# A change to a kernel

A Trainium2 kernel in raw Bass. Each change is traced through the code before it is run; then its result is given, and at the end why.

## The inputs

From the reference program:

~~~python
kernel_name = 'mk_prb_d1_jaxref_r4_c800f6'
_drawn_inputs = setup_inputs
def setup_inputs(seed: int=0):
    np.random.seed(seed)
    _w = jnp.asarray
    def _L0_attn_setup():
        import jax, jax.numpy as jnp
        import numpy as np
        B, S, D = (2, 512, 256)
        N_HEADS, N_KV_HEADS = (16, 4)
        HEAD_DIM = D // N_HEADS
        KV_GROUPS = N_HEADS // N_KV_HEADS
        ROPE_BASE = 10000.0
        def _apply_rope(t, cos, sin):
            t1, t2 = jnp.split(t, 2, axis=-1)
            return jnp.concatenate([t1 * cos - t2 * sin, t1 * sin + t2 * cos], axis=-1)
        key = jax.random.key(seed)
        ks = jax.random.split(key, 5)
        s = 0.02
        return {'x': jax.random.normal(ks[0], (B, S, D), dtype=jnp.float32), 'wq': jax.random.normal(ks[1], (D, D), dtype=jnp.float32) * s, 'wk': jax.random.normal(ks[2], (D, N_KV_HEADS * HEAD_DIM), dtype=jnp.float32) * s, 'wv': jax.random.normal(ks[3], (D, N_KV_HEADS * HEAD_DIM), dtype=jnp.float32) * s, 'wo': jax.random.normal(ks[4], (D, D), dtype=jnp.float32) * s}
    _L0_attn_in = _L0_attn_setup()
    def _L0_ffn_setup():
        import jax, jax.numpy as jnp
        import numpy as np
        B, N, D = (4, 512, 256)
        SPARSITY = 0.01
        key = jax.random.key(seed)
        k1, k2, k3 = jax.random.split(key, 3)
        x = jax.random.normal(k1, (B, N, D), dtype=jnp.float32)
        spatial = jax.random.normal(k2, (D, D), dtype=jnp.float32) * 0.02
        freq = jnp.fft.fft(spatial, axis=-1)
        k = int(D * SPARSITY)
        mag = jnp.abs(freq)
        kth = jax.lax.top_k(mag, k)[0][:, -1:]
        w_sparse = jnp.where(mag >= kth, freq, 0.0 + 0j)
        bias = jax.random.normal(k3, (D,), dtype=jnp.float32) * 0.01
        return {'x': x, 'w_freq_real': jnp.real(w_sparse).astype(jnp.float32), 'w_freq_imag': jnp.imag(w_sparse).astype(jnp.float32), 'bias': bias}
    _L0_ffn_in = _L0_ffn_setup()
    _d = {'L0_attn_x': _L0_attn_in['x'], 'L0_attn_wq': _L0_attn_in['wq'], 'L0_attn_wk': _L0_attn_in['wk'], 'L0_attn_wv': _L0_attn_in['wv'], 'L0_attn_wo': _L0_attn_in['wo'], 'L0_ffn_w_freq_real': _L0_ffn_in['w_freq_real'], 'L0_ffn_w_freq_imag': _L0_ffn_in['w_freq_imag'], 'L0_ffn_bias': _L0_ffn_in['bias']}
    _x0 = _d['L0_attn_x']
    _d['L0_attn_x'] = jax.random.normal(jax.random.fold_in(jax.random.key(seed), 1), (2, 2048, 256), dtype=_x0.dtype)
    del _x0
    return _d
def setup_inputs(seed=0):
    import zlib
    import numpy as np
    out = dict(_drawn_inputs(seed))
    spreads = {}
    factors = {'L0_attn_wq': 8.0,
     'L0_attn_wk': 8.0,
     'L0_attn_wv': 8.0,
     'L0_attn_wo': 8.0,
     'L0_ffn_bias': 27.383}
    for name, (base, spread) in spreads.items():
        noise = np.random.default_rng([zlib.crc32(name.encode()), seed]).standard_normal(out[name].shape)
        drawn = base * np.exp(spread * noise) if base else spread * noise
        out[name] = jnp.asarray(drawn.astype(out[name].dtype))
    for name, factor in factors.items():
        out[name] = (out[name] * factor).astype(out[name].dtype)
    return out
~~~

## The kernel

This version passes the check below. Parts that the changes do not touch are left out, as marked.

~~~python
import concourse.bass as bass
from concourse import mybir
from contextlib import ExitStack
def attention_fourier_block(nc, x, wq, wk, wv, wo, w_re, w_im, bias, dft, rope, out):
    fp32 = mybir.dt.float32
    bf16 = mybir.dt.bfloat16
    f32r = mybir.dt.float32r
    ALU = mybir.AluOpType
    ACT = mybir.ActivationFunctionType
    AX = mybir.AxisListType
    P = 128
    NB, SEQ, D = x.shape
    KV = 4
# ... lines 14 to 19 left out
    CH = 512
    CT = CH // P
    NJ = SEQ // CH
    CHUNKS = NB * NJ
    STEPS = CHUNKS * KV
    BTILES = SEQ // P
    ROWS = 3 * HD
    FULL = ROWS + 2
    HALF = 64
    KS = NJ + 2
    XS = 4
    OS = 6
    TWO = OS * CH // D
# ... lines 33 to 35 left out
    LAG = 2
    DEEP = 3
    VW = HD + 1
# ... lines 39 to 45 stand in the diff
    BY_HALF = (0, 2, 1, 3)
    USES = (4, 4, 2, 2)
    PART_ROWS = (0, 0, 1)
# ... lines 49 to 51 left out
    scratch = nc.dram_tensor("parts_scratch", [CHUNKS, 2, D + KD, CH], fp32, kind="Internal").ap()
# ... lines 53 to 68 left out
    UNITS = [units(n // KV % NJ) for n in range(STEPS)]
# ... lines 70 to 77 left out
        return n, g - BEGIN[n]
    A_USES, LAST_OF = [], []
    for n in range(STEPS):
# ... lines 81 to 88 stand in the diff
        since = at - late
        if since < 4:
            return None
# ... lines 92 to 94 left out
    def schedule():
        pe, act, dve, pool, dma = [], 0.0, 0.0, [], []
        now, mode, half = 0.0, "", [0.0, 0.0]
        ring = [0.0] * len(OPENING)
# ... lines 99 to 113 stand in the diff
                for cc in range(CHUNKS - 1) for h in range(2) for kind, i in (("e", 0), ("e2", 0), ("e3", 0), ("e3", 1))]
        normed = {}
        on_at = {}
# ... lines 117 to 119 left out
        def add_pool(ready, rank, job):
            nonlocal asked
            asked += 1
            pool_jobs.append((ready, rank, asked, job))
        def run_pool(until):
            nonlocal pool_free
            while pool_jobs:
                at = max(pool_free, min(e[0] for e in pool_jobs))
# ... lines 128 to 133 left out
                pool_free = at + took
# ... lines 135 to 161 left out
        def issue_dma(ready, job):
# ... lines 163 to 166 left out
            sp_free = start + count * (0.62 if job[0] in ("shift", "store") else 0.45)
# ... lines 168 to 180 left out
            elif job[0] == "out":
                outs[job[1], job[2]] = landed
                if job[2] == 1 and job[1] + NJ < CHUNKS:
                    waiting_x.append((landed, job[1] + NJ))
# ... lines 185 to 190 left out
        def run_dma():
# ... lines 192 to 201 left out
            for e in list(waiting_x):
                if e[0] <= now:
                    waiting_x.remove(e)
# ... lines 205 to 350 left out
        def do_stage():
            job = stage.pop(0)
            took = {"t": 0.45, "qk": 1.75, "v": 1.0}[job[0]]
            stage.insert(0, job)
            ready = stage_ready()
            stage.pop(0)
            end = full("full", took, ready)
            pe.append(job)
            if job[0] == "t":
                take(job, on_act(end, 0.53))
                if job[2] == 1:
                    xnT_at[job[1]] = act + 0.1
            elif job[0] == "qk":
# ... lines 364 to 370 stand in the diff
                take(job, on_act(end, 0.32))
        def do_back():
            job = back[0]
# ... lines 374 to 385 left out
            else:
                end = full("full", 1.8, ready)
                take(job, on_act(end, 0.32, adds.get((cc, h - 1, job[3]) if h else (cc - 1, 1, job[3]), 0.0)))
                e3_at[cc, h, job[3]] = end
                for k, e in enumerate(pool_jobs):
# ... lines 391 to 397 stand in the diff
            for t in range(2):
                add_pool(0.0, 2.0, ("ones", slot, t))
        while next_v < TOTAL or back or ahead < CT:
            if late is None and next_a == len(A_USES) and not stage and not back:
# ... lines 402 to 430 left out
            else:
                first = min(ready.values())
                assert first < big, (ready, next_b, next_v, next_a, stage[:1], back[:1])
# ... lines 434 to 441 left out
        run_pool(now)
        return pe, pool, dma, bank, seq_a, late
    PE_ORDER, POOL_ORDER, DMA_ORDER, BANK, SEQ_A, LATE = schedule()
# ... lines 445 to 450 stand in the diff
            n, u = where(job[1])
            if u == 0:
# ... lines 453 to 459 left out
        elif job[0] not in ("a", "x3"):
# ... lines 461 to 465 left out
    def back_job(e):
        return SEQ_A.index(("e", e // 2, e % 2))
# ... lines 468 to 474 left out
    with ctx:
# ... lines 476 to 483 left out
        k_st = sb("k_st", [P, KS, KV, CH], f32r)
# ... lines 485 to 501 left out
        sin_sb = sb("sin_sb", [P, SEQ], fp32)
# ... lines 503 to 509 left out
        ident = sb("ident", [P, P], fp32)
# ... lines 511 to 517 left out
        bn = sb("bn", [P, CHUNKS * CT, 6], fp32)
        stat = sb("stat", [P, CHUNKS * CT, 2], fp32)
        var = sb("var", [P, CHUNKS * CT], fp32)
        std = sb("std", [P, CHUNKS * CT], fp32)
        rstd = sb("rstd", [P, CHUNKS * CT], fp32)
        tmp = sb("tmp", [P, CHUNKS * CT], fp32)
        tmp2 = sb("tmp2", [P, CHUNKS * CT], fp32)
        pmax = sb("pmax", [P, R, CT, NJ], fp32)
# ... lines 526 to 528 left out
        rl = sb("rl", [P, 2, NH], fp32)
        psA = pb("psA", [P, 4, 512], fp32)
        psS = pb("psS", [P, RING, 512], fp32)
# ... lines 532 to 538 stand in the diff
            "psO_zeroed",
            "bank_full", "bank_free", "a_full", "a_free", "pv_done", "o_copied", "diag_masked",
            "smax_ready", "spart_ready", "spartT_ready", "shift_in_0", "shift_in_1",
            "rl_ready", "o_normed", "out_ready", "out_stored",
            "end_turned", "end_rl", "end_normed", "end_back", "end_copied", "end_full", "end_added")}
        x_in = [sem(f"x_in{c}") for c in range(NJ)]
        stored = (S["stored_0"], S["stored_1"])
        q_in = [sem(f"q_in{n}") for n in range(2 * KV)]
        k_in = [sem(f"k_in{cc}") for cc in range(CHUNKS)]
# ... lines 548 to 559 left out
        def slot_of(cc):
            return cc % KS
        def q_loads(n):
            return n // (2 * KV) + (0 if n % (2 * KV) in (2, 3) else 1)
        def xt(cc, i):
            return cc % NJ * CT + i
        def key_slot(n, tile):
# ... lines 567 to 573 stand in the diff
            return sum(4 for k in range(m % 2, m, 2))
        def diags_upto(g):
            return sum(1 for k in range(g) if diag_of(k) is not None)
# ... lines 577 to 582 left out
        def _(sp):
            def store(m):
                if m in FIRST:
                    sp.wait_ge(S["first_parts"], 2 * FIRST.index(m) + 2)
                else:
                    sp.wait_ge(S["parts_done"], 2 * turned_by_pool(m) + 2)
                cc = m // 3
                w = KV if m % 3 == 0 else 2 * KV
                at = D if m % 3 == 0 else (m % 3 - 1) * P
                for half in range(2):
                    for part in range(2):
                        rows = scratch[cc, part, at:at + w * HD, :].rearrange("(h m n) s -> m h n s", m=2, n=N8)
# ... lines 595 to 601 stand in the diff
                    for row, part in enumerate(KEY_ROWS):
                        sp.dma_start(k_st[t * HALF + row * HD:t * HALF + (row + 1) * HD, slot_of(cc), :, :].bitcast(fp32),
                                     scratch[cc, part, D:D + KD, :].rearrange("(g d) s -> d g s", g=KV)).then_inc(k_in[cc], 16)
            def load_q(n, t):
                cc, g = n // KV, n % KV
                m = 3 * cc + 1 + t
                sp.wait_ge(stored[m % 2], 16 * (stores_before(m) + 4))
                if n >= 2 * KV:
                    sp.wait_ge(S["pv_done"], BEGIN[n - 2 * KV + 1])
                at = slice(t * P + 2 * g * HD, t * P + 2 * (g + 1) * HD)
                for row, part in enumerate(PART_ROWS):
                    sp.dma_start(q_st[t * HALF + row * HD:t * HALF + (row + 1) * HD, n % (2 * KV), :, :].bitcast(fp32),
                                 scratch[cc, part, at, :].rearrange("(h d) s -> d h s", d=HD)).then_inc(q_in[n % (2 * KV)], 16)
            def load_first_q(t, rest):
                m = 1 + t
                sp.wait_ge(stored[m % 2], 16 * (stores_before(m) + 4))
                steps = slice(1, KV) if rest else slice(0, 1)
                at = slice(t * P + 2 * HD, (t + 1) * P) if rest else slice(t * P, t * P + 2 * HD)
                for row, part in enumerate(PART_ROWS):
                    sp.dma_start(q_st[t * HALF + row * HD:t * HALF + (row + 1) * HD, steps, :, :].rearrange("d g r s -> d (g r) s").bitcast(fp32),
                                 scratch[0, part, at, :].rearrange("(h d) s -> d h s", d=HD)).then_inc(q_in[1 if rest else 0], 16)
            def load_shift(n):
                sp.wait_ge(S["spartT_ready"], n + 1)
                for t in range(2):
                    rows = q_st[t * HALF + ROWS:t * HALF + FULL, n % (2 * KV), :, :].bitcast(fp32)
                    rows = rows.rearrange("o r (i k s) -> o (r i) k s", i=CT, k=CT)
                    for k in range(CT):
                        sp.dma_start(rows[:, :, k, :], spartT[32 * k + 16 * t:32 * k + 16 * (t + 1), n % 2, :]).then_inc(shift_in[n % 2], 16)
            def store_out(cc, h):
                sp.wait_ge(S["out_ready"], CT * cc + 2 * h + 2)
                sp.dma_start(out_v[:, CT * cc + 2 * h:CT * cc + 2 * h + 2, :], x_sb[:, xt(cc, 2 * h):xt(cc, 2 * h) + 2, :]).then_inc(S["out_stored"], 16)
            for m in range(2):
                sp.dma_start(rope_sb[:, m, 0:CT, :], rope[m, 0:CH, :].rearrange("(t p) n -> p t n", p=P)).then_inc(S["rope_in"], 16)
            for i in range(CT):
                sp.dma_start(x_sb[:, i:i + 1, :], x_v[:, i:i + 1, :]).then_inc(x_in[0], 16)
            sp.dma_start(wq_raw, wq.rearrange("(c p) n -> p c n", p=P)).then_inc(S["wqk_in"], 16)
            sp.dma_start(wk_raw, wk.rearrange("(c p) n -> p c n", p=P)).then_inc(S["wqk_in"], 16)
            sp.dma_start(wf[:, 0], w_re.rearrange("(c p) n -> p c n", p=P)).then_inc(S["dft_in"], 16)
            sp.dma_start(wf[:, 1], w_im.rearrange("(c p) n -> p c n", p=P)).then_inc(S["dft_in"], 16)
            sp.dma_start(dft_sb, dft.rearrange("m (c p) n -> p m c n", p=P)).then_inc(S["dft_in"], 16)
            for m in range(2):
                sp.dma_start(rope_sb[:, m, CT:BTILES, :], rope[m, CH:SEQ, :].rearrange("(p t) n -> p t n", p=P)).then_inc(S["rest_in"], 16)
            sp.dma_start(w_sb[:, :, VC0:VC0 + KD], wv.rearrange("(c p) n -> p c n", p=P)).then_inc(S["wv_in"], 16)
            for c in range(1, NJ):
                sp.dma_start(x_sb[:, c * CT:(c + 1) * CT, :], x_v[:, c * CT:(c + 1) * CT, :]).then_inc(x_in[c], 16)
            sp.dma_start(bias_sb[:, :], bias.rearrange("(a n) -> a n", a=1).broadcast_to([P, D])).then_inc(S["bias_in"], 16)
            sp.dma_start(wo_sb[:, :, :], wo.rearrange("(c p) n -> p c n", p=P)).then_inc(S["wo_in"], 16)
            sp.dma_start(x_two, x_v[:, BTILES:BTILES + TWO, :]).then_inc(S["x_two_in"], 16)
            sp.dma_start(x_last, x_v[:, BTILES + TWO:2 * BTILES, :]).then_inc(S["x_two_in"], 16)
            store(0)
# ... lines 652 to 658 stand in the diff
                if job[0] == "shift":
                    load_shift(job[1])
                elif job[0] == "store":
                    store(job[1])
# ... lines 663 to 669 left out
                else:
                    cc = job[1]
                    sp.wait_ge(S["out_stored"], 32 * (cc - NJ + 1))
                    sp.dma_start(x_sb[:, xt(cc, 0):xt(cc, CT), :], x_v[:, CT * cc:CT * (cc + 1), :]).then_inc(x_in[cc % NJ], 16)
            for t in range(CT):
                sp.wait_ge(S["end_added"], t + 1)
                at = CT * (CHUNKS - 1) + t
                sp.dma_start(out_v[:, at:at + 1, :], x_sb[:, xt(CHUNKS - 1, t):xt(CHUNKS - 1, t) + 1, :]).then_inc(S["out_stored"], 16)
            sp.wait_ge(S["out_stored"], 32 * (CHUNKS - 1) + 16 * CT)
        @block.gpsimd
        def _(pool):
            def half(t):
# ... lines 682 to 688 stand in the diff
                                    pattern=[[-1, P]], channel_multiplier=1).then_inc(S["ident_ready"], 1)
            nc.gpsimd.memset(mask_l[:, :, :], 0.0).then_inc(S["const_ready"], 1)
            nc.gpsimd.memset(mask_r[:, :, :], 0.0).then_inc(S["const_ready"], 1)
            nc.gpsimd.memset(v_sb[:, :, :, :], 0.0).then_inc(S["const_ready"], 1)
            pool.wait_ge(S["const_ready"], 3)
            nc.gpsimd.memset(v_sb[:, :, :, HD:HD + 1], 1.0).then_inc(S["const_ready"], 1)
            pool.wait_ge(S["const_ready"], 4)
            for t in range(2):
                made = 4 + 6 * t
                nc.gpsimd.affine_select(out=mask_l[half(t), 0, :], in_=mask_l[half(t), 0, :], compare_op=ALU.not_equal, fill=1.0, base=0,
                                        pattern=[[-1, P]], channel_multiplier=1).then_inc(S["const_ready"], 1)
                nc.gpsimd.affine_select(out=mask_l[half(t), 1, 0:P - 1], in_=mask_l[half(t), 1, 0:P - 1], compare_op=ALU.not_equal, fill=1.0, base=HALF,
                                        pattern=[[-1, P - 1]], channel_multiplier=1).then_inc(S["const_ready"], 1)
                for h in range(2):
                    nc.gpsimd.affine_select(out=mask_r[half(t), h, :], in_=mask_r[half(t), h, :], compare_op=ALU.is_ge, fill=NEG, base=0,
                                            pattern=[[-1, HALF]], channel_multiplier=1).then_inc(S["const_ready"], 1)
                pool.wait_ge(S["const_ready"], made + 4)
                nc.gpsimd.affine_select(out=mask_l[half(t), 1, 0:HALF], in_=mask_l[half(t), 1, 0:HALF], compare_op=ALU.not_equal, fill=1.0, base=-(HALF - 1),
                                        pattern=[[0, HALF]], channel_multiplier=1).then_inc(S["const_ready"], 1)
                nc.gpsimd.affine_select(out=mask_r[half(t), 1, :], in_=mask_r[half(t), 1, :], compare_op=ALU.not_equal, fill=NEG, base=-(HALF - 1),
                                        pattern=[[0, HALF]], channel_multiplier=1).then_inc(S["const_ready"], 1)
                pool.wait_ge(S["const_ready"], made + 6)
            def normalise(cc):
                pool.wait_ge(x_in[cc % NJ], 16 * (cc // NJ + (CT if cc % NJ == 0 else 1)))
# ... lines 713 to 727 left out
            def rotate(m, s):
                span = slice(m // 3 % NJ * CH, (m // 3 % NJ + 1) * CH)
                base, made = 4 * turned_by_pool(m), 2 * turned_by_pool(m)
                other = parts[:, m % 2, 1, :].bitcast(fp32)
                if s == 0:
                    pool.wait_ge(S["bank_free"], BANK["qk", m] + 1)
                    if made > 0:
                        pool.wait_ge(S["parts_done"], made)
                    nc.gpsimd.tensor_tensor(turn[:, :], qc[:, m % 2, :], cos_sb[:, span], ALU.mult).then_inc(S["turn_done"], 1)
                elif s == 1:
                    pool.wait_ge(S["turn_done"], base + 1)
                    pool.wait_ge(stored[m % 2], 16 * stores_before(m))
                    nc.gpsimd.tensor_tensor(other[0:HALF, :], qc[HALF:P, m % 2, :], sin_sb[HALF:P, span], ALU.mult).then_inc(S["turn_done"], 1)
                    pool.wait_ge(S["turn_done"], base + 2)
                elif s == 2:
                    pool.wait_ge(S["turn_done"], base + 2)
                    nc.gpsimd.tensor_tensor(other[HALF:P, :], qc[0:HALF, m % 2, :], sin_sb[0:HALF, span], ALU.mult).then_inc(S["turn_done"], 1)
                    pool.wait_ge(S["turn_done"], base + 3)
                elif s == 3:
                    pool.wait_ge(S["turn_done"], base + 3)
                    nc.gpsimd.tensor_tensor(turn[:, :], turn[:, :], other, ALU.add).then_inc(S["turn_done"], 1)
                elif s == 4:
                    pool.wait_ge(S["turn_done"], base + 4)
                    nc.gpsimd.tensor_copy(parts[:, m % 2, 0, :], turn[:, :]).then_inc(S["parts_done"], 1)
                else:
                    pool.wait_ge(S["parts_done"], made + 1)
                    nc.gpsimd.tensor_tensor(parts[:, m % 2, 1, :], turn[:, :], parts[:, m % 2, 0, :].bitcast(fp32), ALU.subtract).then_inc(S["parts_done"], 1)
# ... lines 755 to 768 left out
            def done_by(job, masks, adds, biases):
                if job[0] == "mask":
                    return S["diag_masked"], masks
                if job[0] == "add":
                    return S["out_ready"], adds
                if job[0] == "bias":
                    return S["bias_added"], biases
# ... lines 776 to 782 stand in the diff
            pool.wait_ge(S["xn_first"], CT)
            repeat = rope_sb[:, :, CT:BTILES, :].rearrange("p m t (o n) -> p m t o n", o=1)
            nc.gpsimd.tensor_copy(rep_cos, repeat[:, 0].broadcast_to([P, BTILES - CT, P // N8, N8])).then_inc(S["rest_ready"], 1)
            for to, span in ((rep_sin, slice(0, 2 * CT)), (rep_sin_rest, slice(2 * CT, 3 * CT))):
                source = repeat[:, 1, span].broadcast_to([P, span.stop - span.start, P // N8 // 2, N8])
# ... lines 788 to 801 stand in the diff
                    masks += 1
                elif job[0] == "add":
                    add_out(job[1], job[2], job[3])
                    adds += 1
                elif job[0] == "bias":
                    add_bias(job[1])
                    biases += 1
                elif job[0] == "n":
                    normalise(job[1])
                elif job[0] == "ones":
                    ones_rows(job[1], job[2])
                else:
                    rotate(job[1], job[2])
                before = job
        @block.scalar
        def _(act):
            def tables(m, k):
                act.wait_ge(S["bank_full"], BANK["rope", m, k] + 1)
                bank = psS[:, BANK["rope", m, k] % RING, :]
                to = (cos_sb, sin_sb)[m]
                if k == 0:
                    nc.scalar.activation(to[:, 0:CH], bank, ACT.Copy).then_inc(S["bank_free"], 1)
                else:
                    rest = to[:, CH:SEQ].rearrange("p (s t) -> p t s", t=BTILES - CT)[:, (k - 1) * CT:k * CT, :]
                    bank = bank.rearrange("p (t s) -> p t s", t=CT)
                    nc.scalar.activation(rest, bank, ACT.Copy).then_inc(S["bank_free"], 1)
            def copy_xnT(cc, c):
                act.wait_ge(S["bank_full"], BANK["t", cc, c] + 1)
                if cc == XS - 1 and c == 0:
                    act.wait_ge(S["bn_ready"], CHUNKS * CT)
                if cc >= XS and c == 0:
                    act.wait_ge(S["bank_full"], BANK["e3", cc - XS, 1, 1] + 1)
                nc.scalar.activation(xnT[:, cc % XS, c, :], psS[:, BANK["t", cc, c] % RING, :], ACT.Copy).then_inc(S["bank_free"], 1)
            def copy_qk(m):
                act.wait_ge(S["bank_full"], BANK["qk", m] + 1)
                if m - 2 in FIRST:
                    act.wait_ge(S["first_turn"], 3 * FIRST.index(m - 2) + 3)
                elif m >= 2:
                    act.wait_ge(S["turn_done"], 4 * turned_by_pool(m - 2) + 3)
                nc.scalar.activation(qc[:, m % 2, :], psS[:, BANK["qk", m] % RING, :], ACT.Copy).then_inc(S["bank_free"], 1)
            def copy_v(cc):
                act.wait_ge(S["bank_full"], BANK["v", cc] + 1)
                if cc < KS:
                    act.wait_ge(S["const_ready"], 4)
                else:
                    act.wait_ge(S["pv_done"], chunk_begin(NJ))
                to = v_sb[:, slot_of(cc) * CT:(slot_of(cc) + 1) * CT, :, 0:HD].rearrange("p t g d -> p (t g) d")
                nc.scalar.activation(to, psS[:, BANK["v", cc] % RING, 0:CT * KD].rearrange("p (t d) -> p t d", d=HD), ACT.Copy).then_inc(S["bank_free"], 1)
            def copy_onT(cc, h):
                act.wait_ge(S["bank_full"], BANK["e2", cc, h] + 1)
                before = ("e3", cc, 0, 1) if h == 1 else ("e3", cc - 1, 1, 1)
                if before in BANK:
                    act.wait_ge(S["bank_full"], BANK[before] + 1)
                nc.scalar.activation(o_nT[:, :, :].rearrange("p i n -> p (i n)"), psS[:, BANK["e2", cc, h] % RING, :], ACT.Copy).then_inc(S["bank_free"], 1)
            def copy_e3(cc, h, i):
# ... lines 857 to 859 left out
                nc.scalar.activation(e3_sb[:, i, :], psS[:, BANK["e3", cc, h, i] % RING, 0:D], ACT.Copy).then_inc(S["bank_free"], 1)
            def roots(lo, hi, k):
                act.wait_ge(S["var_ready"], k + 1)
                nc.scalar.activation(std[:, lo:hi], var[:, lo:hi], ACT.Sqrt).then_inc(S["std_ready"], 1)
            def exps(g, k):
                n, u = where(g)
                _, s0, count, _ = UNITS[n][u]
                hp, w = R // count, CH - s0
# ... lines 868 to 872 left out
                nc.scalar.activation(prob[:, g % DEEP, r0:r0 + hp, s0:CH],
                                     bank_at(bank)[:, 0:hp * w].rearrange("p (h s) -> p h s", h=hp), ACT.Exp).then_inc(S["bank_free"], 1)
            def copy_sums(n):
# ... lines 876 to 878 left out
                if n == 0:
                    act.wait_ge(S["bn_ready"], CHUNKS * CT)
                nc.scalar.activation(oraw[:, n % OS, :], psO[:, :], ACT.Copy).then_inc(S["o_copied"], 1)
            def copy_first(m, c):
# ... lines 883 to 888 stand in the diff
            copy_xnT(0, 0)
            copy_xnT(0, 1)
            roots(CT, 2 * CT, 1)
            copy_qk(0)
# ... lines 893 to 915 stand in the diff
                    copy_sums(job[1])
                elif job[0] == "t":
                    copy_xnT(job[1], job[2])
                elif job[0] == "qk":
                    copy_qk(job[1])
                elif job[0] == "v":
                    copy_v(job[1])
# ... lines 923 to 926 left out
            for t in range(CT):
                act.wait_ge(S["end_back"], t + 1)
                if t >= 2:
                    act.wait_ge(S["end_full"], t - 1)
                else:
                    act.wait_ge(S["bank_full"], BANK["e3", CHUNKS - 2, 1, 1] + 1)
# ... lines 933 to 939 stand in the diff
                            dve.wait_ge(x_in[t // CT], 16 * CT if t == 0 else 16)
                        rows = x_sb[:, t, :]
                    else:
                        if t == BTILES:
# ... lines 944 to 949 stand in the diff
                dve.wait_ge(S["stat_ready"], hi)
                nc.vector.tensor_scalar(var[:, lo:hi], stat[:, lo:hi, 1], EPS, None, ALU.add).then_inc(S["var_ready"], 1)
            def newton(lo, hi, k):
                bt = slice(lo, hi)
# ... lines 954 to 963 left out
            def rotate(m):
                dve.wait_ge(S["bank_free"], BANK["qk", m] + 1)
                span = slice(m // 3 * CH, (m // 3 + 1) * CH)
                k = FIRST.index(m)
                if k > 0:
                    dve.wait_ge(S["first_parts"], 2 * k)
                nc.vector.tensor_tensor(turn_0[0:HALF, 1, :], qc[HALF:P, m % 2, :], sin_sb[HALF:P, span], ALU.mult).then_inc(S["first_turn"], 1)
                nc.vector.tensor_tensor(turn_0[HALF:P, 1, :], qc[0:HALF, m % 2, :], sin_sb[0:HALF, span], ALU.mult).then_inc(S["first_turn"], 1)
                nc.vector.tensor_tensor(turn_0[:, 0, :], qc[:, m % 2, :], cos_sb[:, span], ALU.mult).then_inc(S["first_turn"], 1)
                dve.wait_ge(S["first_turn"], 3 * k + 3)
                nc.vector.tensor_tensor(turn_0[:, 0, :], turn_0[:, 0, :], turn_0[:, 1, :], ALU.add).then_inc(S["first_sum"], 1)
                dve.wait_ge(S["first_sum"], k + 1)
                if m >= 2:
                    dve.wait_ge(stored[m % 2], 16 * stores_before(m))
                nc.vector.tensor_copy(parts[:, m % 2, 0, :], turn_0[:, 0, :]).then_inc(S["first_parts"], 1)
                dve.wait_ge(S["first_parts"], 2 * k + 1)
                nc.vector.tensor_tensor(parts[:, m % 2, 1, :], turn_0[:, 0, :], parts[:, m % 2, 0, :].bitcast(fp32), ALU.subtract).then_inc(S["first_parts"], 1)
# ... lines 981 to 1011 left out
            def normalise_out(v):
# ... lines 1013 to 1023 left out
                for i in range(2):
                    o = psA[:, two + i, :].rearrange("p (g r w) -> p g r w", g=KV, r=R)
                    nc.vector.tensor_tensor(o_n[:, i, :].rearrange("p (r g d) -> p g r d", r=R, g=KV), o[:, :, :, 0:HD],
                                            rl[:, i, :].rearrange("p (g r o) -> p g r o", g=KV, o=1).broadcast_to([P, KV, R, HD]),
                                            ALU.mult).then_inc(S["o_normed"] if i == 0 else S["a_free"], 1)
            def spread(m):
                source = rope_sb[:, m, 0:CT, :].rearrange("p t (o n) -> p t o n", o=1).broadcast_to([P, CT, P // N8 // 2, N8])
                for h in range(2):
                    to = rep_first[:, m, :, h * N8:(h + 1) * N8, :]
                    if m == 1 and h == 1:
                        nc.vector.tensor_scalar(to, source, -1.0, None, ALU.mult).then_inc(S["rep_ready"], 1)
                    else:
                        nc.vector.tensor_copy(to, source).then_inc(S["rep_ready"], 1)
            def normalise(cc):
                for i in range(CT):
                    t = CT * cc + i
                    nc.vector.tensor_scalar(xn[:, i, :], x_sb[:, t, :], stat[:, t, 0:1], rstd[:, t:t + 1], ALU.subtract, ALU.mult).then_inc(S["xn_first"], 1)
            nc.vector.memset(psO[:, :], 0.0).then_inc(S["psO_zeroed"], 1)
# ... lines 1042 to 1048 stand in the diff
                    for twice in range(2):
                        at = KC0 + m * HALF + twice * 32
                        nc.vector.tensor_copy(w_sb[:, c, at:at + 32].rearrange("p (g n) -> p g n", g=KV),
                                              wk_raw[:, c, :].rearrange("p (g m n) -> p m g n", m=2, n=N8)[:, m]).then_inc(S["w_ready"], 1)
            for c in range(KC):
                for t in range(2):
                    for m in range(2):
                        nc.vector.tensor_scalar(w_sb[:, c, QC0 + t * P + m * HALF:QC0 + t * P + (m + 1) * HALF].rearrange("p (g r n) -> p g r n", g=KV, r=2),
                                                wq_raw[:, c, t * P:(t + 1) * P].rearrange("p (r g m n) -> p m g r n", g=KV, m=2, n=N8)[:, m],
                                                float(HD) ** -0.5, None, ALU.mult).then_inc(S["w_ready"], 1)
# ... lines 1059 to 1077 stand in the diff
                else:
                    reduce(v)
                    if v in LAST_USE:
                        n = LAST_USE.index(v)
                        shift(n, v)
            for t in range(CT):
# ... lines 1084 to 1091 left out
                else:
                    dve.wait_ge(S["bank_full"], BANK["e2", CHUNKS - 2, 1] + 1)
                o = end_turn_bank(t).rearrange("p (g r w) -> p g r w", g=KV, r=R)
                nc.vector.tensor_tensor(o_n[:, t % 2, :].rearrange("p (r g d) -> p g r d", r=R, g=KV), o[:, :, :, 0:HD],
                                        rl[:, t % 2, :].rearrange("p (g r o) -> p g r o", g=KV, o=1).broadcast_to([P, KV, R, HD]), ALU.mult).then_inc(S["end_normed"], 1)
            for t in range(CT):
                dve.wait_ge(S["end_full"], t + 1)
                if t == 0:
                    dve.wait_ge(S["bias_added"], CHUNKS)
# ... lines 1101 to 1103 left out
        def _(pe):
# ... lines 1105 to 1113 left out
            def slot_free(v):
                if v >= 2:
                    pe.wait_ge(S["a_free"], v - 1)
                else:
                    pe.wait_ge(S["m_copied"], KC)
                return 2 * (v % 2)
            def tables(m, k):
                bank = bank_of(("rope", m, k))
                for i in range(CT):
                    last = nc.tensor.transpose(bank[:, i * P:(i + 1) * P], tile_of(m, k * CT + i).rearrange("p h n -> p (h n)"), ident[:, :])
                last.then_inc(S["bank_full"], 1)
# ... lines 1125 to 1133 left out
            def project_qk(m):
                cc = m // 3
                pe.wait_ge(S["bank_free"], BANK["t", cc, 1] + 1)
                bank = bank_of(("qk", m))
                for c in range(KC):
                    last = mm(bank, w_sb[:, c, block_cols(m)], xnT[:, cc % XS, c, :], start=(c == 0), stop=(c == KC - 1))
                last.then_inc(S["bank_full"], 1)
            def project_v(cc):
                bank = bank_of(("v", cc))
                for i in range(CT):
                    for c in range(KC):
                        last = mm(bank[:, i * KD:(i + 1) * KD], xnT[:, cc % XS, c, i * P:(i + 1) * P], w_sb[:, c, VC0:VC0 + KD], start=(c == 0), stop=(c == KC - 1))
                last.then_inc(S["bank_full"], 1)
            def a_use(v, o):
# ... lines 1148 to 1161 left out
                lo = (heads[o * per] // 2) * HALF
# ... lines 1163 to 1196 left out
            def scores(g, k):
# ... lines 1198 to 1203 left out
                for h in range(hp):
                    r = BY_HALF[k] if hp == 1 else k * hp + h
                    lo = (r // 2) * HALF
# ... lines 1207 to 1225 left out
            def dft_first(m):
                for c in range(KC):
# ... lines 1228 to 1231 left out
                    last.then_inc(S["dft_first"], 1)
# ... lines 1233 to 1256 left out
            pe.wait_ge(S["ident_ready"], 2)
            def warm(count):
                for _ in range(count):
                    mm(psA[:, 3, 0:P], ident[:, :], ident[:, :], start=True, stop=True)
            warm(WARM[0])
            pe.wait_ge(S["rep_ready"], 4)
            tables(0, 0)
            tables(1, 0)
# ... lines 1265 to 1267 left out
            pe.wait_ge(S["w_ready"], 4 * KC)
            project_qk(0)
            pe.wait_ge(S["w_ready"], 8 * KC)
            project_qk(1)
# ... lines 1272 to 1289 stand in the diff
                    for d in range(KC):
# ... lines 1291 to 1298 stand in the diff
                if job[0] == "b":
                    scores(job[1], job[2])
                elif job[0] == "a":
# ... lines 1302 to 1306 left out
                elif job[0] == "qk":
                    project_qk(job[1])
                elif job[0] == "v":
                    project_v(job[1])
# ... lines 1311 to 1353 left out
~~~

## The check

Each version is built for the chip and then run in the instruction-level simulator with its race detector on. The run must end, and the outputs must be finite and agree with the reference within bounds. A version can fail by a data race, a semaphore race, a deadlock, NaN or inf, wrong values, a read of memory that it has not written, or a refusal by the build. The simulator fills memory that was never written with NaN and refuses most reads of bytes that still belong to an earlier tile. The race detector takes semaphore waits and drains, with what follows from them, as order. Queue order serves between TensorE's matmuls and transposes, except in the row-tile case below; on another engine it does not order a compute instruction's write after an earlier compute instruction's read, whatever the distance. It also counts as data races, when nothing orders them, two engines on one PSUM bank and 32-partition quadrant, reads included; two matmuls from different row tiles of one tiling mode into one bank and quadrant; and two Pool instructions in which different Q7 cores both read or both write the same 16 partitions, the cores being counted from each operand's start partition. A wait on an engine's compute instruction covers its earlier compute instructions. Most reads of SBUF or PSUM bytes last written under another tensor's name are refused, padding included.

## Change 1, to the kernel above

~~~diff
--- before.py
+++ after.py
@@ -39,7 +39,6 @@
     GW = 32
     NEG = -1.0e30
     WARM = (10, 20)
-    NEWTON_AT = 4
     EPS = 1e-5
     QC0, KC0, VC0 = 0, D, D + P
     WCOLS = D + P + KD
@@ -81,8 +80,8 @@
         A_USES += [("a", n, m, use) for m, use in enumerate(a_uses(n // KV % NJ))]
         LAST_OF.append(A_USES[-1])
     OPENING = [("rope", 0, 0), ("rope", 1, 0), ("t", 0, 0), ("t", 0, 1), ("qk", 0), ("qk", 1), ("rope", 0, 1), ("rope", 1, 1)]
-    OPENING += [("qk", 2), ("t", 1, 0), ("t", 1, 1), ("rope", 0, 2), ("rope", 1, 2), ("rope", 0, 3), ("rope", 1, 3)]
-    OPENING += [("qk", 3), ("v", 0), ("qk", 4), ("v", 1)]
+    OPENING += [("t", 1, 0), ("t", 1, 1), ("qk", 2), ("qk", 3), ("qk", 4)]
+    OPENING += [("rope", 0, 2), ("rope", 1, 2), ("rope", 0, 3), ("rope", 1, 3), ("v", 0)]
     def turn_before(at, late):
         if late is None or at < late:
             return at - RING
@@ -99,15 +98,15 @@
         bank, slots, seq_a = {}, [], []
         exp_at, mask_at, pv_at, copied, shifted = {}, {}, [], [], {}
         next_b, next_v, next_a, a_part = (0, 0), 0, 0, 1
-        pool_free, sp_free, dma_free = -8.0, 1.0, 2.0
+        pool_free, sp_free, dma_free = -6.0, 1.0, 1.0
         pool_jobs, dma_jobs = [], []
         k_ready = {}
         q_ready, xnT_at, x_at = {n: 0.0 for n in range(KV)}, {0: 0.0, 1: 0.0}, {c: 6.0 for c in range(NJ)}
-        xn_at, e3_at, turned, adds, outs = {}, {}, {}, {}, {}
-        qc_at, parts_at, stored = {3: -8.0, 4: -1.0}, {2: 0.0}, {1: 0.0, 2: 0.0}
+        xn_at, e3_at, turned, adds, outs = {}, {}, {3: -8.0}, {}, {}
+        qc_at, parts_at, stored = {4: -8.0}, {3: -6.0}, {2: -4.0, 3: 0.0}
         aside_at, beside, asked = 0.0, 0, 0
-        started, loads, waiting_x, norms = {3}, [], [], set()
-        stage = [("qk", 5)]
+        started, loads, waiting_x, norms = {4}, [], [], set()
+        stage = [("qk", 5), ("v", 1)]
         stage += [("t", cc, c) if kind == "t" else (("qk", 3 * cc + c) if kind == "qk" else ("v", cc))
                  for cc in range(2, CHUNKS) for kind, c in (("t", 0), ("t", 1), ("qk", 0), ("qk", 1), ("qk", 2), ("v", 0))]
         back = [("e", cc, h) if kind == "e" else (("e2", cc, h) if kind == "e2" else ("e3", cc, h, i))
@@ -364,7 +363,7 @@
                 m = job[1]
                 take(job, on_act(end, 0.53, turned.get(m - 2, 0.0) if m >= 5 else 0.0))
                 qc_at[m] = act + 0.1
-                if m - 1 in parts_at or m == 3:
+                if m - 1 in parts_at:
                     started.add(m)
                     add_pool(act + 0.1, 1.0, ("r", m, 0))
             else:
@@ -391,7 +390,7 @@
                     if e[3] == ("bias", cc):
                         pool_jobs[k] = (e[0], 0.6) + e[2:]
                 add_pool(act + 0.1, 0.7, ("add", cc, h, job[3]))
-        add_pool(-8.0, 1.0, ("r", 3, 0))
+        add_pool(-6.0, 1.0, ("r", 4, 0))
         for cc in range(2):
             add_pool(0.0, 2.5, ("bias", cc))
         for slot in range(2, KS):
@@ -445,6 +444,8 @@
     for k, job in enumerate(OPENING):
         BANK[job] = k
     LAST_USE = [SEQ_A.index(use) for use in LAST_OF]
+    ROOTS_JOB = next(job for job in PE_ORDER if job[0] == "b")
+    ROOTS_BACK = next(job[1] for job in PE_ORDER[PE_ORDER.index(ROOTS_JOB):] if job[0] == "a") + 2
     ACT_ORDER, waiting = [], []
     for job in PE_ORDER:
         if job[0] == "pv":
@@ -532,7 +533,7 @@
         psO = pb("psO", [P, 512], fp32)
         S = {name: sem(name) for name in (
             "wqk_in", "wv_in", "rope_in", "rest_in", "dft_in", "bias_in", "wo_in", "x_two_in",
-            "ident_ready", "const_ready", "ones_ready", "rep_ready", "rest_ready", "negated", "w_ready", "dft_first", "t_copied", "dft_second", "m_copied",
+            "ident_ready", "const_ready", "ones_ready", "ones_first", "rep_ready", "rest_ready", "negated", "w_ready", "dft_first", "t_copied", "dft_second", "m_copied",
             "bn_ready", "stat_ready", "var_ready", "std_ready", "newton",
             "xn_first", "xn_ready", "bias_added",
             "first_turn", "first_sum", "first_parts", "turn_done", "parts_done", "stored_0", "stored_1",
@@ -567,7 +568,7 @@
             return slot_of(n // KV // NJ * NJ + tile // CT)
         def block_cols(m):
             return slice(KC0, KC0 + P) if m % 3 == 0 else slice(QC0 + (m % 3 - 1) * P, QC0 + (m % 3) * P)
-        FIRST = (0, 1, 2)
+        FIRST = (0, 1, 2, 3)
         def turned_by_pool(m):
             return m - len(FIRST)
         def stores_before(m):
@@ -595,7 +596,10 @@
                         sp.dma_start(rows[half], parts[half * HALF:half * HALF + w * N8, m % 2, part, :].bitcast(fp32)).then_inc(stored[m % 2], 16)
             def load_k(cc):
                 sp.wait_ge(stored[3 * cc % 2], 16 * (stores_before(3 * cc) + 4))
-                sp.wait_ge(S["ones_ready"], 2 * (slot_of(cc) + 1))
+                if slot_of(cc) < 2:
+                    sp.wait_ge(S["ones_first"], 2 * (slot_of(cc) + 1))
+                else:
+                    sp.wait_ge(S["ones_ready"], 2 * (slot_of(cc) - 1))
                 if cc >= KS:
                     sp.wait_ge(S["pv_done"], chunk_begin(NJ))
                 for t in range(2):
@@ -652,7 +656,10 @@
             store(1)
             load_k(0)
             store(2)
-            for rest in (False, True):
+            load_first_q(0, False)
+            load_first_q(1, False)
+            store(3)
+            for rest in (True,):
                 for t in range(2):
                     load_first_q(t, rest)
             for job in DMA_ORDER:
@@ -682,7 +689,7 @@
                 return slice(t * HALF, (t + 1) * HALF)
             def ones_rows(slot, t):
                 nc.gpsimd.memset(k_st[t * HALF + 32:(t + 1) * HALF, slot, :, :].bitcast(fp32), -1.0).then_inc(S["ones_ready"], 1)
-                pool.wait_ge(S["ones_ready"], 2 * slot + t + 1)
+                pool.wait_ge(S["ones_ready"], 2 * (slot - 2) + t + 1)
             nc.gpsimd.memset(ident[:, :], 0.0).then_inc(S["ident_ready"], 1)
             pool.wait_ge(S["ident_ready"], 1)
             nc.gpsimd.affine_select(out=ident[:, :], in_=ident[:, :], compare_op=ALU.not_equal, fill=1.0, base=0,
@@ -776,7 +783,7 @@
                 if job[0] == "n":
                     return S["xn_ready"], CT * (job[1] - 1)
                 if job[0] == "ones":
-                    return S["ones_ready"], 2 * job[1] + job[2] + 1
+                    return S["ones_ready"], 2 * (job[1] - 2) + job[2] + 1
                 m, s = job[1], job[2]
                 return (S["turn_done"], 4 * turned_by_pool(m) + s + 1) if s < 4 else (S["parts_done"], 2 * turned_by_pool(m) + s - 3)
             pool.wait_ge(S["rest_in"], 32)
@@ -788,14 +795,10 @@
                 nc.gpsimd.tensor_copy(to[:, :, 0:N8, :], source).then_inc(S["rest_ready"], 1)
                 nc.gpsimd.tensor_scalar(to[:, :, N8:2 * N8, :], source, -1.0, None, ALU.mult).then_inc(S["rest_ready"], 1)
             pool.wait_ge(S["rest_ready"], 5)
-            for t in range(2):
-                ones_rows(0, t)
-            for t in range(2):
-                ones_rows(1, t)
             pool.wait_ge(S["first_parts"], 2 * len(FIRST))
-            before, masks, adds, biases = ("ones", 1, 1), 0, 0, 0
+            before, masks, adds, biases = ("start",), 0, 0, 0
             for job in POOL_ORDER:
-                if job[0] == "ones" or (job[0] == "r" and job[2] in (1, 2)):
+                if before[0] != "start" and (job[0] == "ones" or (job[0] == "r" and job[2] in (1, 2))):
                     pool.wait_ge(*done_by(before, masks, adds, biases))
                 if job[0] == "mask":
                     mask_diag(job[1])
@@ -883,6 +886,13 @@
                 act.wait_ge(S["dft_first"], 2 * m + c + 1)
                 nc.scalar.activation(tT[:, m, c, :], psA[:, 2 * m + c, 0:D], ACT.Copy,
                                      scale=(1.0 if m == 0 else -1.0) / D).then_inc(S["t_copied"], 1)
+            def ones_rows(slot, t):
+                half = slice(t * HALF + 32, (t + 1) * HALF)
+                nc.scalar.activation(k_st[half, slot, :, :].rearrange("p g s -> p (g s)"), ident[half, 0:1].broadcast_to([32, KV * CH]), ACT.Copy,
+                                     scale=0.0, bias=-1.0).then_inc(S["ones_first"], 1)
+            act.wait_ge(S["ident_ready"], 2)
+            ones_rows(0, 0)
+            ones_rows(0, 1)
             roots(0, CT, 0)
             tables(0, 0)
             tables(1, 0)
@@ -893,23 +903,25 @@
             copy_qk(1)
             tables(0, 1)
             tables(1, 1)
-            copy_qk(2)
             copy_xnT(1, 0)
             copy_xnT(1, 1)
+            copy_qk(2)
+            ones_rows(1, 0)
+            ones_rows(1, 1)
             for m in range(2):
-                tables(0, 2 + m)
-                tables(1, 2 + m)
                 for c in range(KC):
                     copy_first(m, c)
-            copy_qk(3)
-            copy_v(0)
+                copy_qk(3 + m)
             for c in range(KC):
                 act.wait_ge(S["dft_second"], c + 1)
                 nc.scalar.activation(m_sb[:, c, :], psA[:, c, 0:D], ACT.Copy).then_inc(S["m_copied"], 1)
-            copy_qk(4)
-            copy_v(1)
-            roots(2 * CT, CHUNKS * CT, 2)
+            for k in range(2, NJ):
+                tables(0, k)
+                tables(1, k)
+            copy_v(0)
             for job in ACT_ORDER:
+                if job == ROOTS_JOB:
+                    roots(2 * CT, CHUNKS * CT, 2)
                 if job[0] == "b":
                     exps(job[1], job[2])
                 elif job[0] == "sums":
@@ -933,7 +945,7 @@
                 nc.scalar.activation(o_nT[:, t % 2, :], end_back_bank(t), ACT.Copy).then_inc(S["end_copied"], 1)
         @block.vector
         def _(dve):
-            def moments(lo, hi, k):
+            def sample(lo, hi):
                 for t in range(lo, hi):
                     if t < BTILES:
                         if t % CT == 0:
@@ -944,6 +956,7 @@
                             dve.wait_ge(S["x_two_in"], 32)
                         rows = x_two[:, t - BTILES, :] if t < BTILES + TWO else x_last[:, t - BTILES - TWO, :]
                     nc.vector.bn_stats(bn[:, t, :], rows).then_inc(S["bn_ready"], 1)
+            def moments(lo, hi):
                 dve.wait_ge(S["bn_ready"], hi)
                 for t in range(lo, hi):
                     nc.vector.bn_aggr(stat[:, t, :], bn[:, t, :]).then_inc(S["stat_ready"], 1)
@@ -1042,7 +1055,8 @@
             dve.wait_ge(S["rope_in"], 32)
             spread(0)
             spread(1)
-            moments(0, CT, 0)
+            sample(0, CT)
+            moments(0, CT)
             dve.wait_ge(S["wqk_in"], 32)
             for c in range(KC):
                 for m in range(2):
@@ -1059,19 +1073,22 @@
             newton(0, CT, 0)
             dve.wait_ge(S["newton"], 5)
             normalise(0)
-            moments(CT, 2 * CT, 1)
+            sample(CT, 2 * CT)
+            moments(CT, 2 * CT)
             dve.wait_ge(S["dft_in"], 48)
             nc.vector.tensor_scalar(wf[:, 2], wf[:, 0], -1.0, None, ALU.mult).then_inc(S["negated"], 1)
             newton(CT, 2 * CT, 1)
             dve.wait_ge(S["newton"], 10)
             dve.wait_ge(S["bank_full"], BANK["t", 0, 1] + 1)
             normalise(1)
-            rotate(0)
-            rotate(1)
-            rotate(2)
-            moments(2 * CT, CHUNKS * CT, 2)
+            for m in FIRST:
+                rotate(m)
+            sample(2 * CT, 6 * CT)
             for v in range(len(SEQ_A)):
-                if v == NEWTON_AT:
+                if v == LAST_USE[0] + 1:
+                    sample(6 * CT, CHUNKS * CT)
+                    moments(2 * CT, CHUNKS * CT)
+                if v == ROOTS_BACK:
                     newton(2 * CT, CHUNKS * CT, 2)
                 if SEQ_A[v][0] == "e":
                     normalise_out(v)
@@ -1272,18 +1289,14 @@
             pe.wait_ge(S["rest_ready"], 5)
             tables(0, 1)
             tables(1, 1)
-            project_qk(2)
             to_xnT(1, 0)
             to_xnT(1, 1)
+            project_qk(2)
             pe.wait_ge(S["dft_in"], 48)
             pe.wait_ge(S["negated"], 1)
             for m in range(2):
-                tables(0, 2 + m)
-                tables(1, 2 + m)
                 dft_first(m)
-            project_qk(3)
-            pe.wait_ge(S["wv_in"], 16)
-            project_v(0)
+                project_qk(3 + m)
             pe.wait_ge(S["t_copied"], 4)
             for c in range(KC):
                 for m in range(2):
@@ -1291,8 +1304,11 @@
                         last = mm(psA[:, c, 0:D], tT[:, m, d, c * P:(c + 1) * P], dft_sb[:, m, d, :],
                                   start=(m == 0 and d == 0), stop=(m == 1 and d == KC - 1))
                 last.then_inc(S["dft_second"], 1)
-            project_qk(4)
-            project_v(1)
+            for k in range(2, NJ):
+                tables(0, k)
+                tables(1, k)
+            pe.wait_ge(S["wv_in"], 16)
+            project_v(0)
             pe.wait_ge(S["const_ready"], 16)
             pe.wait_ge(S["wo_in"], 16)
             for job in PE_ORDER:
~~~

### Trace

1. The hunks in diff order.
 - `NEWTON_AT` goes.
 - `OPENING` (ring order of psS banks, `BANK`) is reordered: "t 1" before "qk 2", qk 3 and 4 before the ropes k=2,3. ("v", 1) moves to `stage`.
 - Cost-model seeds: job 4 is now Pool's first rotation.
 - `ROOTS_JOB`, `ROOTS_BACK` are new (ACT roots, DVE newton).
 - Semaphore `ones_first` is new.
 - `FIRST` becomes (0, 1, 2, 3): DVE rotates m=3.
 - `load_k` waits on `ones_first` for slots 0 and 1, otherwise `ones_ready`.
 - SP: `store(3)` before the rest of the first q loads.
 - Pool: slots 0 and 1 of the ones rows removed, counts shifted by 4, `before` is ("start",).
 - ACT: `ones_rows` into k_st, new opening order, roots at `ROOTS_JOB`.
 - DVE: `moments` split into `sample` and `moments`; `rotate` over `FIRST`; samples deferred.
 - PE: opening order.

2. Ring order. The new list is rope00=0, rope10=1, t00=2, t01=3, qk0=4, qk1=5, rope01=6, rope11=7, t10=8, t11=9, qk2=10, qk3=11, qk4=12, rope02=13, rope12=14, rope03=15, rope13=16, v0=17. PE issues tables(0,1), tables(1,1), to_xnT(1,0), to_xnT(1,1), qk2, dft_first(0), qk3, dft_first(1), qk4, dft second, then tables k=2 and k=3, then v0. ACT drains in the same sequence. Order agrees, so each `bank_free` count names the right job.

3. psA in the opening. `dft_first` m,c is copied out by `copy_first` from `psA[:, 2 * m + c, 0:D]`. The second product writes `psA[:, c, 0:D]` only after `pe.wait_ge(S["t_copied"], 4)`. ACT issues copy_first(0,*), copy_qk(3), copy_first(1,*), copy_qk(4), then the m_sb copies. copy_qk(4) waits `first_turn` 3*2+3=9, from rotate(2); copy_qk(3) waits 6. DVE reaches these without needing anything later from ACT, so no cycle closes.

4. Ones rows on ACT. The output is `k_st[half, slot]`, 32 partitions from 32 or 96, 2048 elements. The input is `ident[half, 0:1]` broadcast to the same count, with scale 0.0 and bias -1.0, giving -1.0. `ident` is complete at `act.wait_ge(S["ident_ready"], 2)`. ScalarE may read and write SBUF. load_k(0) waits `ones_first` 2, load_k(1) waits 4, and slot 2 waits `ones_ready` 2; Pool's counts 2*(slot-2)+t+1 give 1, 2 for slot 2. All increments of `ones_first` are ACT's, in order. This closes.

5. SP. `store(3)` waits first_parts 2*3+2=8, the last rotate of DVE. rotate(3) waits `stored[1]` 16*stores_before(3)=64 before writing parts slot 1, which is store(1)'s four DMAs. SP issued store(1) without needing m=3. load_first_q(0,False) already waits `stored[1]` 64 before store(3) adds more. This closes.

6. rotate(3) on DVE. Does it read a finished rope table? It takes `span = slice(m // 3 * CH, (m // 3 + 1) * CH)`, so columns 512 to 1023 of sin_sb and cos_sb. The writer for k>0 is `to[:, CH:SEQ].rearrange("p (s t) -> p t s", t=BTILES - CT)[:, (k - 1) * CT:k * CT, :]`. With SEQ=2048, BTILES=16 and CT=4, t has 12 values, and column 512 + 12*s + t belongs to table k = 1 + t//4. For s=0, columns 512 to 515 come from k=1, 516 to 519 from k=2, 520 to 523 from k=3. The load `"(p t) n -> p t n"` interleaves the same way. So chunk 1 needs all of k=1, 2, 3, not k=1 alone.

7. What orders that read after tables k=2 and k=3? The only waits before the three `first_turn` products are `dve.wait_ge(S["bank_free"], BANK["qk", m] + 1)`, here 12, and `first_parts` 6. Count 12 covers rings 0 to 11: rope01 and rope11, but not rings 13 to 16. The stored wait follows the products. Previously the k=2 and k=3 tables stood ahead of qk3 in `OPENING`, so the qk3 count covered them.
 Can another DVE wait carry it? rotate(2) waits `stored[0]` 64, from store(0), which depends on rotate(0). `sample(2 * CT, 6 * CT)` comes after. None reaches tables k=2. On the other side, `tables` on ACT waits only `bank_full`, whose PE transposes do not wait for rotate(3). Hence ACT's writes at rings 13 to 16 and DVE's reads of sin_sb and cos_sb at columns 516 and up have no order.

8. Actual timing. ACT's copy_qk(4) needs first_turn 9, then the two m_sb copies behind the second dft, then four 512-wide table copies. DVE after its ninth `first_turn` has an add, a copy and a subtract before rotate(3). The two run close together, and rotate(3) may well read unfilled NaN columns. The unordered pair exists either way.

9. Pool's first job, rotate(4), has the same span: m // 3 % NJ = 1. It waits `BANK["qk", 4] + 1` = 13, again short of rings 13 to 16, and `first_parts` 8. This is a second instance of the same hole.

10. Deferred statistics. DVE runs `moments(2 * CT, ...)` at LAST_USE[0]+1, after shift(0). ACT's roots stand before the first "b", waiting var_ready 3. The first scores need shift(0), whose "a" products do not need ACT's first exp, so this seems to have no cycle. The helper lines in the middle of the schedule are left out.

11. Weighing. The ring order, the ones rows and the stores close. The moved tables leave `sin_sb` and `cos_sb` chunk 1 read by DVE, and by Pool, with no order against ACT's writes for k=2 and k=3. NaN from unfilled columns depends on timing; the missing order is there on every schedule. The forecast is a data race on the rope tables.

Verdict before the run: it fails with a data race (chance of passing: 4 in 100).

### Result

The version read memory that it had not written, or went out of bounds.

~~~text
RuntimeError: Attempt to read data for sbuf tensor sin_sb (id: 15) accessed memory that's partially uninitialized
~~~

## Trying a fix

Steps 6 and 7: the partly uninitialized `sin_sb` is read by `rotate(3)`, whose first product spans columns 512 to 1023. Its `bank_free` wait stops at 12; rope tables k=2 and k=3 finish at 17. Waiting there also covers step 9's Pool reads, through `first_parts` 8.

~~~diff
--- before.py
+++ after.py
@@ -976,5 +976,5 @@
                 nc.vector.tensor_tensor(rstd[:, bt], tmp[:, bt], tmp2[:, bt], ALU.mult).then_inc(S["newton"], 1)
             def rotate(m):
-                dve.wait_ge(S["bank_free"], BANK["qk", m] + 1)
+                dve.wait_ge(S["bank_free"], (BANK["qk", m] if m < 3 else BANK["rope", 1, NJ - 1]) + 1)
                 span = slice(m // 3 * CH, (m // 3 + 1) * CH)
                 k = FIRST.index(m)
~~~

Count 17 puts every rope table before `rotate(3)`, and Pool's `rotate(4)` follows through `first_parts` 8. No cycle is visible: ACT reaches those tables after `copy_qk(4)`, which needs only `first_turn` 9, and PE needs nothing of `rotate(3)` for them. The main risk is a fault that the early stop hid, in the deferred statistics or in left-out lines around the new job order. Chance of passing: 80 in 100.

The patched version deadlocked.

~~~text
DeadlockException: Deadlock detected!
simulate(): machine quiescent with 23 timeline(s) still parked — deadlock:
  core 0 I-1807: parked on SemWait { wait: SyncWait { sync_type: semaphore, id: 136, ant_name: Some("bank_full"), wait_mode: sem_ge_imm, wait_value: Some(23), wait_reg: None }, receive_overhead_ns: 8 }
  core 0 I-1809: parked on DeviceAcquire { device: Engine { engine: Activation, component: WAIT_STAGE }, role: OTHER, parts: DeviceParts { mask: 65535, mode: 0 } }
  core 0 I-1811: parked on DeviceAcquire { device: Engine { engine: Activation, component: WAIT_STAGE }, role: OTHER, parts: DeviceParts { mask: 65535, mode: 0 } }
  core 0 I-1813: parked on DeviceAcquire { device: Engine { engine: Activation, component: WAIT_STAGE }, role: OTHER, parts: DeviceParts { mask: 65535, mode: 0 } }
[cut]
~~~

### A second try, on top of the first

The `sin_sb` read is gone and another fault shows. ACT waits for `bank_full` 23, ring 22. `OPENING` fills rings 0 to 17; of 18 to 21 only `qk` 5 and `v` 1 can avoid `newton`, so two are score banks and PE passed the first "b". The change runs `newton` at `ROOTS_BACK`, two uses past the first "a" behind that "b". `reduce` must therefore first see those uses. Likely PE stops before the second, at `t` 2 or at a product behind Pool's `normalise(2)`, which needs `newton`. Without `+ 2`, DVE needs only uses started before that "b", plus ACT's roots, which stand before its exponentials. That keeps the deferral; index `LAST_USE[0] + 1` or later keeps `moments` ahead.

~~~diff
--- before.py
+++ after.py
@@ -446,5 +446,5 @@
     LAST_USE = [SEQ_A.index(use) for use in LAST_OF]
     ROOTS_JOB = next(job for job in PE_ORDER if job[0] == "b")
-    ROOTS_BACK = next(job[1] for job in PE_ORDER[PE_ORDER.index(ROOTS_JOB):] if job[0] == "a") + 2
+    ROOTS_BACK = next(job[1] for job in PE_ORDER[PE_ORDER.index(ROOTS_JOB):] if job[0] == "a")
     ACT_ORDER, waiting = [], []
     for job in PE_ORDER:
~~~

DVE now reaches `newton` after work that PE starts before the first "b", and `std_ready` 3 comes from ACT ahead of that job's exponentials, so nothing behind `normalise(2)` feeds the wait. `moments` still comes first, since the first scores need `LAST_USE[0]`. What weighs against it is that the blocking PE job is inferred, and that later waits or races in left-out lines have not yet been reached. Chance of passing: 75 in 100.

The patched version passed the check.

The check confirms both patches together, neither alone; the patched version was not run on a chip. Count 17 cures the early table reads, and `newton` at `ROOTS_BACK` cures the stall by no longer waiting for later uses. The blocking PE job, and with it the reading of rings 18 to 21, stays a guess at left-out lines. Given up: two uses of deferral for `newton`. The wait for 17 gives up nothing valid, since `rotate(3)` reads columns of every table with k=1, 2 or 3, the last at ring 16.

## Why change 1 failed

A `bank_full` or `bank_free` count covers only the ring positions below it, so a reader of a rope table has to await a count past every table that fills its span, or something that is itself ordered after those tables. Before the change the k=2 and k=3 tables stood ahead of `("qk", 3)` in `OPENING`, and DVE's first rotations stopped at m=2, so the awaited qk count covered them.

The second fault falls under another rule: work ahead of a result in an engine's queue may not await anything whose producer stands behind a consumer of that result. DVE's `newton` feeds Pool's `normalise(2)`, and through it PE's later transposes. At `ROOTS_BACK` with `+ 2` it stood behind two reductions of products that PE issues after the first "b". The body of `normalise` on Pool, the full job order and the PE job that closed the circle are not printed, so this path is inferred; the run shows only that removing the `+ 2` ended the deadlock.

The missing table order would be a fault on a chip too: the Trainium skill's overview says engines synchronise only through semaphores, so the rotation could use stale table values.

The trace in hindsight. Steps 6 and 7 found the first fault. The error is in step 11, "The forecast is a data race on the rope tables". Step 8 had noted that rotate(3) "may well read unfilled NaN columns", yet the race was ranked first because it exists on every schedule, although the work that step 8 lists before each side is longer on ACT's side.

The printed order favoured the read. After the ninth `first_turn`, DVE has three instructions and a stored wait before rotate(3), with the qk3 copy already issued earlier. ACT still had copy_qk(4), two m_sb copies behind `dft_second`, and then the tables. Exact times are not printed, so this is a lean rather than a proof.

Step 9's second instance is real in the failing version. In the patched version Pool's wait for `first_parts` 8 carries the order, since rotate(3) now follows the tables.

Step 10 missed the second fault. Its "this seems to have no cycle" follows the statistics to ACT's roots and stops there; it does not follow `newton` at `ROOTS_BACK` on to Pool's `normalise(2)` and the PE jobs behind it.

To carry over. When table-filling jobs move later in a ring whose counts also guard the tables' readers, map each read span to the tables that fill it and check that the count awaited covers their ring positions, or that another wait carries the order. If the reader likely arrives before the last of the tables that first fill its span, forecast an uninitialised read ahead of a race. When a computation is deferred in one engine's queue, follow its result through every consumer and check that none stands ahead of what the deferred place awaits.
